# A change to a kernel

A Trainium2 kernel in raw Bass. Each change is traced through the code before it is run; then its result is given, and at the end why.

## The inputs

From the reference program:

~~~python
kernel_name = 'mk_gnn_resnorm_d4_gnn_r32_8f9b25'
~~~

The reference program's inputs, by name, type and shape:

~~~text
x: float32 [50000, 128]
src: int32 [25000]
dst: int32 [25000]
edge_attr_16: float32 [25000, 16]
L0_gnn_W_neigh: float32 [256, 128]
L0_gnn_b_neigh: float32 [128]
L1_gnn_W1: float32 [128, 128]
L1_gnn_W2: float32 [128, 128]
L2_gnn_Wl: float32 [512, 128]
L2_gnn_bl: float32 [512]
L2_gnn_Wr: float32 [512, 128]
L2_gnn_br: float32 [512]
L2_gnn_We: float32 [512, 16]
L2_gnn_att: float32 [4, 128]
L2_gnn_conv_bias: float32 [128]
L2_gnn_g1: float32 [128]
L2_gnn_beta1: float32 [128]
L2_gnn_W1: float32 [256, 128]
L2_gnn_b1: float32 [256]
L2_gnn_W2: float32 [128, 256]
L2_gnn_b2: float32 [128]
L2_gnn_g2: float32 [128]
L2_gnn_beta2: float32 [128]
L3_gnn_W1: float32 [128, 128]
L3_gnn_att_src1: float32 [2, 64]
L3_gnn_att_dst1: float32 [2, 64]
L3_gnn_b1: float32 [128]
L3_gnn_Wsk1: float32 [128, 128]
L3_gnn_bsk1: float32 [128]
L3_gnn_W2: float32 [128, 128]
L3_gnn_att_src2: float32 [2, 64]
L3_gnn_att_dst2: float32 [2, 64]
L3_gnn_b2: float32 [128]
L3_gnn_Wsk2: float32 [128, 128]
L3_gnn_bsk2: float32 [128]
~~~

## The kernel

This version passes the check below. Parts that the changes do not touch are left out, as marked.

~~~python
from contextlib import ExitStack
import numpy as np
import concourse.bass as bass
from concourse import mybir
F32, I32, F16, BF16, U16 = mybir.dt.float32, mybir.dt.int32, mybir.dt.float16, mybir.dt.bfloat16, mybir.dt.uint16
ALU, ACT, AX = mybir.AluOpType, mybir.ActivationFunctionType, mybir.AxisListType
P = 128
D = 128
NODES, EDGES = 50000, 25000
GB = 4
BLOCK = P * GB
SLOT = 4
NB = SLOT * -(-NODES // (SLOT * BLOCK))
NPAD = NB * BLOCK
GC, SLOTS = 7, 4
TURN = GC * SLOTS
# ... lines 17 to 19 left out
ROW = D + 4
HEADS, HD = 4, 4 * D
ATT_IN = 16
WD = 2 + ATT_IN
WS = 2
LOW = 256
HIGH = NPAD // LOW
BIG = 1.0e30
GCN_BETA = (float(np.log(np.float32(1.5))), float(np.log(np.float32(1.25))))
# ... lines 29 to 35 stand in the diff
EQ = EPAD // TILE
EV, FED = 4, 10
TILE_TURN = 40
assert NPAD % LOW == 0 and HIGH <= LOW and J % TURN == 0
assert NPAD % TILE == 0 and TILES % TILE_TURN == 0 and EPAD % TILE == 0 and EQ <= P and J == 2 * EQ and STEPS <= 512
class Phase:
    def __init__(self, nc, name, freed=""):
        self.nc, self.name, self.stack, self.sems = nc, name, ExitStack(), []
        self.freed_names, self.freed = freed.split(), []
    def free_slots(self, engine):
        for sems in self.freed:
            for s in sems:
                engine.sem_inc(s, 1)
    def sb(self, name, shape, dt=F32):
        return self.stack.enter_context(self.nc.sbuf_tensor(f"{self.name}_{name}", shape, dt))
    def ps(self, name, shape, dt=F32):
        return self.stack.enter_context(self.nc.psum_tensor(f"{self.name}_{name}", shape, dt))
    def sem(self, name):
        s = self.nc.alloc_semaphore(f"{self.name}_{name}")
        self.sems.append(s)
        return s
    def __enter__(self):
        return self
    def __exit__(self, *e):
        if e[0] is None:
            self.nc.clear_and_free_semaphores(self.sems)
            self.nc.all_engine_barrier()
        self.stack.close()
class Slots(list):
    base = 0
def slot_sems(ph, name, slots=SLOT):
    sems = Slots(ph.sem(f"{name}{s}") for s in range(slots))
    if name in ph.freed_names:
        sems.base = 1
        ph.freed.append(sems)
    return sems
def done(engine, sems, turn, s, per_turn=1):
    engine.wait_ge(sems[s], (turn + 1) * per_turn + sems.base)
def free(engine, sems, turn, s, per_turn=1):
    assert sems.base == 1
    engine.wait_ge(sems[s], turn * per_turn + 1)
def bank_free(engine, sems, turn, s, per_turn=1, banks=1):
# ... lines 78 to 80 left out
def pass_on(sp, sems, to):
    with sp.Fori(0, TURNS) as turn:
        for s in range(SLOTS):
            done(sp, sems, turn, s, 16 * GC)
            sp.sem_inc(to[s], 1)
class Keep:
    pass
def constants(nc, keep, stack):
    def sb(name, shape, dt=F32):
        return stack.enter_context(nc.sbuf_tensor(name, shape, dt))
    keep.ident, keep.ones = sb("ident", [P, P]), sb("ones", [P, P])
    keep.ident_h, keep.ones_h = sb("ident_h", [P, P], F16), sb("ones_h", [P, P], F16)
    keep.tri_h, keep.iota_h = sb("tri_h", [P, P], F16), sb("iota_h", [P, LOW], F16)
    keep.ones_b, keep.ident_b = sb("ones_b", [P, P], BF16), sb("ident_b", [P, P], BF16)
    keep.eps, keep.minus_half, keep.minus_one = (sb(n, [P, GB]) for n in ("eps", "minus_half", "minus_one"))
    keep.node_of, keep.from_one, keep.chunk_no = sb("node_of", [P, TILE]), sb("from_one", [P, STEPS]), sb("chunk_no", [P, 2])
    with Phase(nc, "const") as ph:
        node_i, from_one_i, chunk_i = ph.sb("node_i", [P, TILE], I32), ph.sb("from_one_i", [P, STEPS], I32), ph.sb("chunk_i", [P, 2], I32)
        iota_i, filled, iota_done = ph.sb("iota_i", [P, LOW], I32), ph.sem("filled"), ph.sem("iota_done")
        shaped = ph.sem("shaped")
        with nc.Block() as block:
            @block.gpsimd
            def _(pool):
                pool.memset(keep.ident[:, :], 0.0).then_inc(filled, 1)
                pool.memset(keep.ones[:, :], 1.0).then_inc(filled, 1)
# ... lines 106 to 108 left out
                pool.iota(from_one_i[:, :], [[1, STEPS]], base=1, channel_multiplier=0).then_inc(iota_done, 1)
                pool.iota(chunk_i[:, :], [[1, 2]], base=1, channel_multiplier=2).then_inc(iota_done, 1)
# ... lines 111 to 129 left out
def sort_pass(nc, keep, name, words, digits, high, load, target):
    with Phase(nc, name, freed="written") as ph:
# ... lines 132 to 149 left out
        loaded, digit_ready = ph.sem("loaded"), ph.sem("digit_ready")
# ... lines 151 to 157 left out
        scattered, written = slot_sems(ph, "scattered", SLOTS), slot_sems(ph, "written", SLOTS)
        with nc.Block() as block:
# ... lines 160 to 167 left out
            def _(dve):
# ... lines 169 to 182 left out
                def hot(turn, s, copied, made):
                    dve.tensor_copy(digs[:, s, :], dig[:, bass.ds(turn * TURN + s * GC, GC)]).then_inc(copied, 1)
# ... lines 185 to 286 left out
    def link(ins):
        n[0] += 1
        ins.then_inc(sem, 1)
        engine.wait_ge(sem, n[0])
# ... lines 291 to 295 left out
    def sb(n, shape, dt=F32):
        return stack.enter_context(nc.sbuf_tensor(f"{name}_{n}", shape, dt))
# ... lines 298 to 315 left out
        after, before = ph.sb("after", [P, 1]), ph.sb("before", [P, 1])
# ... lines 317 to 321 left out
        loaded, chain, preset = ph.sem("loaded"), ph.sem("chain"), ph.sem("preset")
# ... lines 323 to 392 left out
def key_reduce(dve, link, keep, e, kind, heads, values, out, run, diag, cand, whole, ends, spread_ps, diag_ready,
               spread_done, n):
    def flat(a):
# ... lines 396 to 425 left out
class Places:
    def __init__(self, engine, sem, first):
        self.engine, self.sem, self.first, self.n = engine, sem, first, 0
# ... lines 429 to 432 left out
    def wait(self, place):
        self.engine.wait_ge(self.sem, self.first + place)
def edge_sum(nc, keep, name, e, agg, prepare, table=None, fetched=0):
    out_width = agg.shape[1]
    with Phase(nc, name, freed="written") as ph:
# ... lines 438 to 442 left out
        cleared, staged, go = ph.sem("cleared"), ph.sem("staged"), ph.sem("go")
        gathered = slot_sems(ph, "gathered", SLOTS)
        scattered, written = slot_sems(ph, "scattered", SLOTS), slot_sems(ph, "written", SLOTS)
        step, summed = ph.sem("step"), ph.sem("summed")
        carried, fix_in, fix_done, fix_out = ph.sem("carried"), ph.sem("fix_in"), ph.sem("fix_done"), ph.sem("fix_out")
        with nc.Block() as block:
# ... lines 449 to 456 left out
            def _(pool):
                bound = pool.to_reg(NPAD - 1)
                pool.wait_ge(cleared, 2)
                def stage(turn, s, of, to, n):
                    pool.tensor_copy(to[:, s, :], of[:, bass.ds(turn * TURN + s * GC, GC)]).then_inc(staged, 1)
# ... lines 462 to 507 left out
            def _(dve):
                dve.memset(msg[:, :, :, :], 0.0).then_inc(cleared, 1)
                dve.memset(fixed[:, :], 0.0).then_inc(cleared, 1)
                dve.wait_ge(cleared, 1)
                per_turn = SLOTS * (GC + prepare.steps)
                with dve.Fori(0, TURNS) as turn:
                    count = Places(dve, step, turn * per_turn)
                    for s in range(SLOTS):
# ... lines 516 to 519 left out
                        def add_before(k, ready):
                            before = msg[:, s, k - 1, 0:D] if k else msg[:, (s - 1) % SLOTS, GC - 1, 0:D]
                            count.wait(max(ready, add_before.last))
                            add_before.last = count(dve.scalar_tensor_tensor(
                                msg[:, s, k, 0:D], before, e.cont[:, bass.ds(turn * TURN + s * GC + k, 1)],
# ... lines 525 to 527 left out
                        count.wait(count.n)
# ... lines 529 to 535 left out
                pe.wait_ge(summed, TURNS * SLOTS)
                pe.matmul(carry_ps[:, 0:D], e.carry[:, :], msg[:, SLOTS - 1, GC - 1, 0:D], start=True, stop=True)\
                    .then_inc(carried, 1)
def walk_tables(nc, keep, name, rows, words, stack):
    e = Edges()
# ... lines 541 to 547 stand in the diff
        high, low = ph.sb("high", [EQ, TILE], BF16), ph.sb("low", [EQ, TILE], BF16)
        first, starts, seen = ph.sb("first", [EQ, 2]), ph.sb("starts", [EQ, 2]), ph.sb("seen", [EQ, 2])
# ... lines 550 to 556 stand in the diff
        loaded, chain, marked, counted = ph.sem("loaded"), ph.sem("chain"), ph.sem("marked"), ph.sem("counted")
        picked, keyed, turned = ph.sem("picked"), ph.sem("keyed"), ph.sem("turned")
        with nc.Block() as block:
            @block.sync
            def _(sp):
                sp.dma_start(pay[:, :, :], rows.rearrange("(q r) w -> q r w", q=EQ)).then_inc(loaded, 16)
            @block.scalar
            def _(act):
                act.wait_ge(turned, 1)
                act.activation(e.other_i[:, :].rearrange("p (q h) -> p h q", h=2), other_ps[:, :, 0:EQ], ACT.Copy)
            @block.vector
            def _(dve):
# ... lines 569 to 571 left out
                link(dve.tensor_scalar(high_i[:, :], key_i[:, :], LOW.bit_length() - 1, None, ALU.logical_shift_right))
# ... lines 573 to 576 left out
                for h in range(2):
                    dve.tensor_scalar(begun[:, h, :], keep.from_one[0:EQ, :], starts[:, h:h + 1], None, ALU.is_ge)\
                        .then_inc(marked, 1)
                for h in range(2):
                    dve.tensor_scalar(opened[:, h, :], keep.from_one[0:EQ, 0:TILES], seen[:, h:h + 1], None, ALU.is_ge)\
                        .then_inc(marked, 1)
                link(dve.tensor_scalar(low_i[:, :], key_i[:, :], LOW - 1, None, ALU.bitwise_and))
                dve.tensor_copy(high[:, :], high_i[:, :]).then_inc(marked, 1)
                dve.tensor_copy(low[:, :], low_i[:, :]).then_inc(marked, 1)
                dve.wait_ge(counted, 1)
                for h in range(2):
                    dve.tensor_scalar(chosen[:, h, :], begun_ps[0:EQ, 0:STEPS], keep.chunk_no[0:EQ, h:h + 1], None, ALU.is_equal)\
                        .then_inc(picked, 1)
                link(dve.tensor_tensor(tile_off[:, :], begun_ps[:, 0:STEPS], keep.from_one[:, :], ALU.subtract))
# ... lines 591 to 603 stand in the diff
                link(dve.tensor_tensor(tile_off[:, :], tile_off[:, :], high_ps[:, 0:STEPS], ALU.add))
                link(dve.scalar_tensor_tensor(e.krel[:, :], tile_off[:, :], float(TILE), low_ps[:, 0:STEPS], ALU.mult, ALU.add))
            @block.tensor
            def _(pe):
                pe.wait_ge(loaded, 16)
                for h in range(2):
                    ins = pe.transpose(other_ps[:, h, 0:EQ], pay[:, h * P:(h + 1) * P, 1], keep.ident[0:EQ, 0:EQ])
                ins.then_inc(turned, 1)
                pe.wait_ge(marked, 6)
                for h in range(2):
                    pe.matmul(begun_ps[:, 0:STEPS], keep.ones_b[0:EQ, :], begun[:, h, :], start=h == 0, stop=h == 1)
                for h in range(2):
                    ins = pe.matmul(opened_ps[:, 0:TILES], keep.ones_b[0:EQ, :], opened[:, h, :], start=h == 0, stop=h == 1)
                ins.then_inc(counted, 1)
                pe.wait_ge(picked, 2)
                for of, to in ((high, high_ps), (low, low_ps)):
# ... lines 620 to 625 left out
def walk(nc, keep, name, e, rows, table, summed, out, start):
    width, fetched = out.shape[1], table.shape[1]
    with Phase(nc, name) as ph:
# ... lines 629 to 632 left out
        ready, hot_ready, steps_done = ph.sem("ready"), ph.sem("hot_ready"), ph.sem("steps_done")
        begun, taken, cleared = ph.sem("begun"), ph.sem("taken"), ph.sem("cleared")
        stored = [ph.sem(f"stored{k}") for k in range(EV)]
        start.memory(ph)
        with nc.Block() as block:
            @block.gpsimd
            def _(pool):
                def landed(g):
                    pool.wait_ge(got[g % 7], 64 * (g // 7 + 1))
                    pool.sem_inc(ready, 1)
# ... lines 643 to 652 left out
            def _(dve):
                start.prepare(dve, rows)
                with dve.Fori(0, BATCHES // HOTS) as turn:
                    for s in range(HOTS):
                        dve.wait_ge(steps_done, turn * (HOTS * STEPB) + (s + 1) * STEPB)
                        for k in range(STEPB):
                            ins = dve.tensor_scalar(hot[:, s, k, :], keep.node_of[:, :],
                                                    e.krel[:, bass.ds(turn * (HOTS * STEPB) + s * STEPB + k, 1)], None, ALU.is_equal)
                        ins.then_inc(hot_ready, 1)
            @block.tensor
            def _(pe):
                for k in range(RING):
                    ins = pe.matmul(bank[:, k * 512:k * 512 + 2 * width], keep.ident_h[:, :],
                                    keep.iota_h[:, 0:1].broadcast_to([P, 2 * width]), start=True, stop=True)
                ins.then_inc(cleared, 1)
                flat = e.table[:, :, :].rearrange("o b w -> o (b w)")
                with pe.Fori(0, BATCHES // HOTS) as turn:
# ... lines 670 to 683 stand in the diff
                                ins = pe.matmul(bank[:, bass.ds(to * 512 + h * width, summed)], hot[:, s, k, h * P:(h + 1) * P],
                                                rows[:, bass.ds(chunk, 1), 0:summed], start=False, stop=False, skip_group_check=True)
                            ins.then_inc(steps_done, 1)
            @block.scalar
            def _(act):
                def tile_bank(k):
                    return bank[:, k % RING * 512:k % RING * 512 + 2 * width].rearrange("p (h d) -> p h d", h=2)
                for k in range(EV):
                    act.sem_inc(stored[k], 16)
                act.sem_inc(taken, 1)
                act.wait_ge(cleared, 1)
                for k in range(RING - 1):
                    start.begin(act, 0, k, tile_bank(k), False).then_inc(begun, 1)
                act.sem_inc(steps_done, HOTS * STEPB)
                def tiles(turn, last):
                    for k in range(TILE_TURN):
                        if k % 4 == 0:
                            _, v = nc.values_load_multi_w_load_instructions(
                                e.close[0:1, bass.ds(turn * TILE_TURN + k, 4)], engines=[mybir.EngineType.Activation], min_val=0,
                                max_val=STEPS + HOTS * STEPB, skip_runtime_bounds_check_because="walk_tables counts steps")
                        act.wait_ge(stored[k % EV], turn * (16 * TILE_TURN // EV) + 16 * (k // EV + 1))
# ... lines 705 to 707 left out
                        start.begin(act, turn, k + RING - 1, tile_bank(k + RING - 1), last).then_inc(begun, 1)
# ... lines 709 to 712 left out
            def _(sp):
                for k in range(FED):
                    start.load(sp, 0, k)
                def tiles(turn, last):
                    for k in range(TILE_TURN):
                        sp.wait_ge(taken, turn * TILE_TURN + k + 2)
                        sp.dma_start(tile_rows(out, turn, k), ev[:, k % EV, :, :]).then_inc(stored[k % EV], 16)
# ... lines 720 to 724 left out
                for k in range(EV):
                    sp.wait_ge(stored[k], 16 * (TILES // EV + 1))
# ... lines 727 to 746 left out
        self.loaded = [ph.sem(f"loaded{n}") for n in range(FED)]
# ... lines 748 to 770 left out
class PrepareAttention:
# ... lines 772 to 776 left out
    def __call__(self, dve, turn, s, msg, count, add_before):
        cols = bass.ds(turn * TURN + s * GC, GC)
        ready = count(dve.tensor_tensor(
# ... lines 780 to 785 left out
class PrepareGatv2:
    steps = (HEADS - 1) * GC
    def __init__(self, keep, xt, wl, bl_parts, alpha):
        self.keep, self.xt, self.wl, self.bl_parts, self.alpha = keep, xt, wl, bl_parts, alpha
    def start(self, block, ph, msg, cleared, written):
# ... lines 791 to 793 left out
        self.xl_ready, self.used, self.first_head = ph.sem("xl_ready"), ph.sem("used"), ph.sem("first_head")
        @block.scalar
        def _(act):
            def copy(turn, c):
                if c % GC == 0:
                    s = c // GC
                    after(act, self.xl_ready, turn, c, GC + 1, TURN)
                    act.activation(xg[:, s % 2].rearrange("p k n -> p (k n)"),
                                   self.xt[:, bass.ds((turn * TURN + c) * P, GC * P)], ACT.Copy).then_inc(copied, 1)
# ... lines 803 to 813 left out
            act.wait_ge(cleared, 1)
# ... lines 815 to 826 left out
    def __call__(self, dve, turn, s, msg, count, add_before):
        ready = [0] * GC
        def head(k, h):
            c = s * GC + k
            part, weight = self.xl_ps[k][:, h * D:(h + 1) * D], self.alpha[:, h, bass.ds(turn * TURN + c, 1)]
            if h == 1:
                dve.wait_ge(self.first_head, turn * TURN + c + 1)
            else:
                count.wait(ready[k])
            ready[k] = count(dve.scalar_tensor_tensor(msg[:, s, k, 0:D], part, weight, msg[:, s, k, 0:D],
                                                      ALU.mult, ALU.add))
        for k in range(0, GC, 2):
# ... lines 839 to 844 left out
            count.wait(ready[pair[-1]])
            dve.sem_inc(self.used, len(pair))
# ... lines 847 to 853 left out
class Steps:
    def __init__(self, engine, sem, turn, per_turn):
        self.engine, self.sem, self.first, self.per_turn, self.n = engine, sem, turn * per_turn, per_turn, 0
    def __call__(self, ins):
        ins.then_inc(self.sem, 1)
        self.n += 1
    def wait(self):
        self.engine.wait_ge(self.sem, self.first + self.n)
LN_EPS = 1e-05
BANKS = 2
NTURN = NB // SLOT
def norm_sums(dve, aside, r, stats, mv, done):
# ... lines 866 to 868 left out
    aside.wait()
# ... lines 870 to 875 left out
def norm_scale(pool, keep, st, mv, rstd, done):
    st(pool.tensor_tensor(rstd, mv[:, :, 1], keep.eps[:, :], ALU.add))
    st.wait()
    pool.tensor_tensor(rstd, rstd, keep.minus_half[:, :], ALU.pow).then_inc(done, 1)
def norm_shift(pool, keep, st, mv, rstd, shift, done):
    st(pool.tensor_tensor(rstd, mv[:, :, 1], keep.eps[:, :], ALU.add))
    st.wait()
    st(pool.tensor_tensor(rstd, rstd, keep.minus_half[:, :], ALU.pow))
    st.wait()
    st(pool.tensor_tensor(shift, mv[:, :, 0], rstd, ALU.mult))
    st.wait()
    pool.tensor_tensor(shift, shift, keep.minus_one[:, :], ALU.mult).then_inc(done, 1)
# ... lines 888 to 892 left out
def norm_apply(dve, r, mv, rstd, out):
    for g in range(GB):
        ins = dve.tensor_scalar(out[:, g, 0:D], r[:, g, :], mv[:, g, 0:1], rstd[:, g:g + 1], ALU.subtract, ALU.mult)
    return ins
def block_rows(a, turn, s):
    return a.rearrange("(t s p g) d -> t s p g d", s=SLOT, p=P, g=GB)[turn, s] if isinstance(turn, int) else \
        a.rearrange("(t s p g) d -> t s p g d", s=SLOT, p=P, g=GB)[bass.ds(turn, 1), s].squeeze(0)
def pipeline(engine, *stages, per_turn=SLOT, total=NB):
    first = max(lag for lag, _ in stages) // per_turn + 1
    def steps(turn, peeled):
        for s in range(per_turn):
            for lag, fn in stages:
                if not peeled or 0 <= turn * per_turn + s - lag < total:
                    fn(turn + (s - lag) // per_turn, (s - lag) % per_turn)
    for turn in range(first):
        steps(turn, True)
    with engine.Fori(first, total // per_turn) as turn:
        steps(turn, False)
# ... lines 911 to 923 stand in the diff
        xt_ps = [ph.ps(f"xt_ps{q}", [P, GB, P]) for q in range(BANKS)]
        at_ps = [ph.ps(f"at_ps{q}", [P, GB, P]) for q in range(BANKS)]
        y_ps = [ph.ps(f"y_ps{s}", [P, GB, D]) for s in range(SLOT)]
        w_ready = ph.sem("w_ready")
        chain, parts_split, parts_in = ph.sem("chain"), ph.sem("parts_split"), ph.sem("parts_in")
        weights, added = ph.sem("weights"), slot_sems(ph, "added")
        x_in, ag_in = slot_sems(ph, "x_in"), slot_sems(ph, "ag_in")
        stored = slot_sems(ph, "stored")
        turned, moved, y_ready, x1_ready, steps = (
            slot_sems(ph, "turned"), slot_sems(ph, "moved"), slot_sems(ph, "y_ready"), slot_sems(ph, "x1_ready"), ph.sem("steps"))
        sums_ready, rstd_ready, cleared, norm_step = (
            slot_sems(ph, "sums_ready"), slot_sems(ph, "rstd_ready"), ph.sem("cleared"), ph.sem("norm_step"))
        with nc.Block() as block:
            @block.sync
            def _(sp):
                sp.dma_start(wa[:, :], w[0:D, :]).then_inc(weights, 16)
                sp.dma_start(wb[:, :], w[D:2 * D, :]).then_inc(weights, 16)
                sp.dma_start(b[:, :], bias.unsqueeze(0)).then_inc(weights, 16)
                sp.wait_ge(parts_split, 1)
                for i in range(3):
                    for g in range(GB):
                        sp.dma_start(bias_parts[i:i + 1, g, :], bias_part[i][:, :]).then_inc(parts_in, 16)
# ... lines 946 to 962 stand in the diff
                    st(pool.tensor_tensor(rstd[:, s, :], mv[:, s, :, 1], keep.minus_half[:, :], ALU.pow))
                    st.wait()
# ... lines 965 to 971 stand in the diff
                pe.wait_ge(parts_in, 16 * 3 * GB)
                def turn_over(turn, s):
                    done(pe, x_in, turn, s, 16)
                    done(pe, meaned, turn, s)
                    bank_free(pe, moved, turn, s, 2, BANKS)
                    for g in range(GB):
                        pe.transpose(xt_ps[s % BANKS][:, g, :], xs[:, s, g, :], keep.ident[:, :])
                    for g in range(GB):
                        ins = pe.transpose(at_ps[s % BANKS][:, g, :], ag[:, s, g, 0:D], keep.ident[:, :])
                    ins.then_inc(turned[s], 1)
                def product(turn, s):
                    done(pe, moved, turn, s, 2)
                    free(pe, x1_ready, turn, s)
# ... lines 985 to 987 left out
                        ins = pe.matmul(y_ps[s][:, g, :], at[:, s, g, :], wb[:, :], start=False, stop=g == GB - 1,
                                        skip_group_check=True)
                    ins.then_inc(y_ready[s], 1)
                pipeline(pe, (2, product), (0, turn_over))
# ... lines 992 to 1001 stand in the diff
                    done(act, added, turn, s)
                    act.dma_start(block_rows(y1, turn, s), o[:, s]).then_inc(stored[s], 16)
                def move(turn, s):
                    done(act, turned, turn, s)
                    free(act, y_ready, turn, s)
                    act.activation(xt[:, s], xt_ps[s % BANKS][:, :, :], ACT.Copy).then_inc(moved[s], 1)
                    act.activation(at[:, s], at_ps[s % BANKS][:, :, :], ACT.Copy).then_inc(moved[s], 1)
                pipeline(act, (3, apply), (0, move), (3, store))
                for s in range(SLOT):
# ... lines 1011 to 1018 stand in the diff
                split_bf16(dve, link, b[:, :], b_rest[:, :], [p[:, :] for p in bias_part])
                dve.sem_inc(parts_split, 1)
                dve.sem_inc(w_ready, 1)
                def sums(turn, s):
                    st = Steps(dve, steps, turn * SLOT + s, NORM_STEPS + GB)
                    done(dve, y_ready, turn, s)
                    for g in range(GB):
                        ins = dve.bn_stats(stats[:, s, g, :], y_ps[s][:, g, :])
                    st(ins)
                    st.wait()
                    dve.sem_inc(steps, 1)
                    st.n += 1
# ... lines 1031 to 1052 stand in the diff
        near = ph.sb("near", [P, D])
        ys, ag = ph.sb("ys", [P, SLOT, GB, ROW]), ph.sb("ag", [P, SLOT, GB, D])
        t, xp, xt = ph.sb("t", [P, SLOT, GB, D]), ph.sb("xp", [P, SLOT, GB, D]), ph.sb("xt", [P, SLOT, GB, P])
        o, r = ph.sb("o", [P, SLOT, GB, D]), ph.sb("r", [P, SLOT, GB, D])
        stats, mv, rstd = ph.sb("stats", [P, SLOT, GB, 6]), ph.sb("mv", [P, SLOT, GB, 2]), ph.sb("rstd", [P, SLOT, GB])
        shift = ph.sb("shift", [P, SLOT, GB])
# ... lines 1059 to 1061 left out
        y_in, ag_in, stored = slot_sems(ph, "y_in"), slot_sems(ph, "ag_in"), slot_sems(ph, "stored")
        own_ready, xp_ready, turned, moved, y_ready, out_ready = (
            slot_sems(ph, n) for n in ("own_ready", "xp_ready", "turned", "moved", "y_ready", "out_ready"))
        sums_ready, rstd_ready, pool_step, steps = slot_sems(ph, "sums_ready"), slot_sems(ph, "rstd_ready"), ph.sem("pool_step"), ph.sem("steps")
        with nc.Block() as block:
            @block.sync
            def _(sp):
                for to, of in zip((w1, w2), w):
                    sp.dma_start(to[:, :], of).then_inc(weights, 16)
                with sp.Fori(0, NTURN) as turn:
                    used = sp.snap(turn + 1)
                    for s in range(SLOT):
                        sp.wait_ge(sums_ready[s], used)
                        sp.dma_start(ys[:, s], block_rows(y1, turn, s)).then_inc(y_in[s], 16)
                        sp.wait_ge(xp_ready[s], used)
                        sp.dma_start(ag[:, s], block_rows(agg, turn, s)).then_inc(ag_in[s], 16)
            @block.gpsimd
            def _(pool):
                def deviation(turn, s):
# ... lines 1081 to 1083 left out
                    st.wait()
                    st(pool.tensor_tensor(shift[:, s, :], mv[:, s, :, 0], rstd[:, s, :], ALU.mult))
                    st.wait()
                    pool.tensor_tensor(shift[:, s, :], shift[:, s, :], keep.minus_one[:, :], ALU.mult).then_inc(rstd_ready[s], 1)
                pipeline(pool, (4, deviation))
            @block.tensor
            def _(pe):
# ... lines 1091 to 1095 left out
                def turn_over(turn, s):
# ... lines 1097 to 1100 left out
                    ins.then_inc(turned[s], 1)
                def product(turn, s):
# ... lines 1103 to 1106 left out
                    ins.then_inc(y_ready[s], 1)
                pipeline(pe, (2, product), (1, turn_over))
            @block.scalar
            def _(act):
                ph.free_slots(act)
                def own(turn, s):
                    done(act, y_in, turn, s, 16)
                    free(act, xp_ready, turn, s)
                    act.activation(t[:, s], ys[:, s, :, 0:D], ACT.Copy, scale=1.0 / 81.0).then_inc(own_ready[s], 1)
                def apply(turn, s):
                    done(act, rstd_ready, turn, s)
                    free(act, stored, turn, s, 16)
                    norm_act(act, r[:, s], rstd[:, s], shift[:, s], o[:, s]).then_inc(out_ready[s], 1)
                def move(turn, s):
                    done(act, turned, turn, s)
                    free(act, y_ready, turn, s)
                    act.activation(xt[:, s], t_ps[s % BANKS][:, :, :], ACT.Copy).then_inc(moved[s], 1)
                def store(turn, s):
                    done(act, out_ready, turn, s)
                    act.dma_start(block_rows(x2, turn, s), o[:, s]).then_inc(stored[s], 16)
# ... lines 1127 to 1130 left out
            def _(dve):
# ... lines 1132 to 1150 left out
                def sums(turn, s):
# ... lines 1152 to 1155 left out
                    st.wait()
# ... lines 1157 to 1159 left out
                    st.wait()
# ... lines 1161 to 1164 left out
                    st.wait()
                    dve.scalar_tensor_tensor(mv[:, s, :, 1], ys[:, s, :, D], LN_EPS, mv[:, s, :, 1], ALU.mult, ALU.add)\
                        .then_inc(sums_ready[s], 1)
# ... lines 1168 to 1174 left out
ATT_PARTS = ((0, 0), (0, 1), (0, 2), (1, 0), (1, 1), (2, 0))
PARTS_IN = len(ATT_PARTS) * ATT_IN + 3
def gatv2_weights(nc, keep, stack, w):
    g = Keep()
    def sb(name, shape, dt=F32):
        return stack.enter_context(nc.sbuf_tensor(f"gat2_{name}", shape, dt))
    g.wl, g.wr, g.att = sb("wl", [P, HD]), sb("wr", [P, HD]), sb("att", [P, HD])
    g.edge, g.bl_parts = sb("edge", [PARTS_IN, HD], BF16), sb("bl_parts", [3, HD], BF16)
    with Phase(nc, "g2w") as ph:
        both = ph.sb("both", [1, 3, HD])
        part, bias_part = ([ph.sb(f"{n}{i}", [1, HD], BF16) for i in range(3)] for n in ("part", "bias_part"))
        we, we_rest = ph.sb("we", [ATT_IN, HD]), ph.sb("we_rest", [ATT_IN, HD])
        we_part = [ph.sb(f"we_part{i}", [ATT_IN, HD], BF16) for i in range(3)]
        loaded, chain, summed, edge_in, spread = (ph.sem("loaded"), ph.sem("chain"), ph.sem("summed"), ph.sem("edge_in"),
                                                 ph.sem("spread"))
        with nc.Block() as block:
            @block.sync
            def _(sp):
                sp.dma_start(both[0:1, 0, :], w["bl"].unsqueeze(0)).then_inc(loaded, 16)
                sp.dma_start(both[0:1, 1, :], w["br"].unsqueeze(0)).then_inc(loaded, 16)
# ... lines 1195 to 1217 left out
def gatv2_logits(nc, keep, e, g, x, xt, logits):
    with Phase(nc, "lg", freed="turned") as ph:
# ... lines 1220 to 1228 left out
        sums = ph.sb("sums", [P, 2, HEADS, GC])
# ... lines 1230 to 1233 left out
        turned = slot_sems(ph, "turned", SLOTS)
# ... lines 1235 to 1237 left out
        with nc.Block() as block:
# ... lines 1239 to 1291 left out
            def _(dve):
                ones = len(ATT_PARTS) * ATT_IN
                dve.memset(parts[:, :, :, ones:PARTS_IN], 1.0).then_inc(parts_ready, 1)
                def split(turn, c):
# ... lines 1296 to 1301 left out
                    def part(first, count):
# ... lines 1303 to 1320 left out
                def score(turn, c):
# ... lines 1322 to 1325 left out
                    for h in range(HEADS):
                        part = slice(h * D, (h + 1) * D)
# ... lines 1328 to 1335 left out
def softmax(nc, keep, e, heads, logits, out, name, make_logits=None, top=None, total=None):
    with Phase(nc, name) as ph:
        mem = reduce_memory(ph, heads)
        red = ph.sb("red", [P, heads, J])
        chain, ready, done = ph.sem("chain"), ph.sem("ready"), ph.sem("done")
        top = top if top is not None else red[:, :, :]
        with nc.Block() as block:
            @block.vector
            def _(dve):
# ... lines 1345 to 1351 left out
                sums = total if total is not None else red[:, :, :]
# ... lines 1353 to 1365 left out
def gatv2_edges(nc, keep, e, w, x, agg):
    with ExitStack() as stack:
# ... lines 1368 to 1370 left out
        alpha = stack.enter_context(nc.sbuf_tensor("alpha", [P, HEADS, J], F32))
# ... lines 1372 to 1376 left out
        def sb(n, shape):
            return stack.enter_context(nc.sbuf_tensor(f"{name}_{n}", shape, F32))
# ... lines 1379 to 1434 left out
def node_gatv2(nc, keep, x2, agg, w, gat, x3, h3):
    with Phase(nc, "n2", freed="f_ready h_out h_ready y_ready turned3 x3_out turned1 x3_ready scaled2 sums1") as ph:
# ... lines 1437 to 1441 left out
        xs, ag = ph.sb("xs", [P, SLOT, GB, D]), ph.sb("ag", [P, SLOT, GB, D])
# ... lines 1443 to 1445 left out
        shift = [ph.sb(f"shift{i}", [P, SLOT, GB]) for i in range(3)]
        stats = [ph.sb(f"stats{i}", [P, SLOT, GB, 6]) for i in range(3)]
        mv, rstd = [ph.sb(f"mv{i}", [P, SLOT, GB, 2]) for i in range(3)], [ph.sb(f"rstd{i}", [P, SLOT, GB]) for i in range(3)]
# ... lines 1449 to 1453 left out
        x_in, ag_in, x3_out, h_out = (slot_sems(ph, n) for n in ("x_in", "ag_in", "x3_out", "h_out"))
        x_added = slot_sems(ph, "x_added")
        scaled2a = ph.sem("scaled2a")
        added, sums1, rstd1, normed1, scaled1 = (slot_sems(ph, n) for n in ("added", "sums1", "rstd1", "normed1", "scaled1"))
        turned1, moved1, f_ready, gelued, y_ready = (slot_sems(ph, n) for n in ("turned1", "moved1", "f_ready", "gelued", "y_ready"))
# ... lines 1459 to 1464 left out
        with nc.Block() as block, nc.allow_non_contiguous_dma(reason="the FFN's first bias, a column for each half"):
            @block.sync
            def _(sp):
# ... lines 1468 to 1481 left out
                with sp.Fori(0, NTURN) as turn:
                    used = sp.snap(turn + 1)
# ... lines 1484 to 1489 left out
            def _(pool):
# ... lines 1491 to 1498 left out
                def deviation(i, sums, out):
# ... lines 1500 to 1511 left out
            def _(dve):
# ... lines 1513 to 1524 left out
                def wait(sem, turn, s):
                    dve.wait_ge(sem, turn * SLOT + s + 1)
# ... lines 1527 to 1658 left out
        self.hs, self.ag = hs, ag
# ... lines 1660 to 1665 left out
        self.h_in, self.ag_in = slot_sems(ph, "h_in"), slot_sems(ph, "ag_in")
# ... lines 1667 to 1674 left out
        st = Steps(dve, a.steps[0], turn * SLOT + s, a.FIRST_STEPS)
# ... lines 1676 to 1694 left out
        st = Steps(dve, a.steps[1], turn * SLOT + s, a.LAST_STEPS)
# ... lines 1696 to 1712 left out
def node_gat(nc, keep, x3, h3, agg, one, two, s2, h2):
    with Phase(nc, "n3", freed="h_out product_ready r_ready share_ready exps_ready u_ready s_out turned added") as ph:
# ... lines 1715 to 1718 left out
        hs, ag, ho = (ph.sb(n, [P, SLOT, GB, ROW]) for n in ("hs", "ag", "ho"))
# ... lines 1720 to 1723 left out
        x_in, added, turned, moved, r_ready, relued = (slot_sems(ph, n) for n in ("x_in", "added", "turned", "moved", "r_ready", "relued"))
# ... lines 1725 to 1727 left out
        with nc.Block() as block, nc.allow_non_contiguous_dma(reason="two biases, a float on each partition"):
            @block.sync
            def _(sp):
# ... lines 1731 to 1737 left out
                with sp.Fori(0, NTURN) as turn:
                    used = sp.snap(turn + 1)
# ... lines 1740 to 1827 left out
def node_last(nc, keep, s2, h2, agg, out):
    with Phase(nc, "n4", freed="weighed stored share_ready exps_ready u_ready out_ready sums_ready") as ph:
        ss, os, r = (ph.sb(n, [P, SLOT, GB, D]) for n in ("ss", "os", "r"))
        hs, ag = (ph.sb(n, [P, SLOT, GB, ROW]) for n in ("hs", "ag"))
        a = Attend(ph, hs, ag)
        stats, mv, rstd = ph.sb("stats", [P, SLOT, GB, 6]), ph.sb("mv", [P, SLOT, GB, 2]), ph.sb("rstd", [P, SLOT, GB])
        s_in, sums_ready, rstd_ready, out_ready, stored = (slot_sems(ph, n) for n in ("s_in", "sums_ready", "rstd_ready", "out_ready", "stored"))
        shift, own_steps, weighed = ph.sb("shift", [P, SLOT, GB]), ph.sem("own_steps"), slot_sems(ph, "weighed")
        dve_steps, pool_steps = ph.sem("dve_steps"), ph.sem("pool_steps")
        with nc.Block() as block:
            @block.sync
            def _(sp):
                with sp.Fori(0, NTURN) as turn:
                    used = sp.snap(turn + 1)
# ... lines 1842 to 1846 left out
            def _(pool):
                def deviation(turn, s):
# ... lines 1849 to 1860 left out
            def _(dve):
                def sums(turn, s):
# ... lines 1863 to 1887 left out
def find_descents(nc, keep, dst, descents):
    with Phase(nc, "fd") as ph:
# ... lines 1890 to 1892 left out
        loaded, chain, counted, summed, preset = (ph.sem(n) for n in ("loaded", "chain", "counted", "summed", "preset"))
# ... lines 1894 to 1917 left out
        loaded, stored = ph.sem("loaded"), ph.sem("stored")
# ... lines 1919 to 1933 left out
        keep = Keep()
# ... lines 1935 to 1990 left out
~~~

## The check

Each version is built for the chip and then run in the instruction-level simulator with its race detector on. The run must end, and the outputs must be finite and agree with the reference within bounds. A version can fail by a data race, a semaphore race, a deadlock, NaN or inf, wrong values, a read of memory that it has not written, or a refusal by the build. The simulator fills memory that was never written with NaN and refuses most reads of bytes that still belong to an earlier tile. The race detector takes semaphore waits and drains, with what follows from them, as order. Queue order serves between TensorE's matmuls and transposes, except in the row-tile case below; on another engine it does not order a compute instruction's write after an earlier compute instruction's read, whatever the distance. It also counts as data races, when nothing orders them, two engines on one PSUM bank and 32-partition quadrant, reads included; two matmuls from different row tiles of one tiling mode into one bank and quadrant; and two Pool instructions in which different Q7 cores both read or both write the same 16 partitions, the cores being counted from each operand's start partition. A wait on an engine's compute instruction covers its earlier compute instructions. Most reads of SBUF or PSUM bytes last written under another tensor's name are refused, padding included.

## Change 1, to the kernel above

~~~diff
--- before.py
+++ after.py
@@ -29,7 +29,9 @@
 FAR = 65536.0
 TILE = 2 * P
 TILES = NPAD // TILE
-STEPB = 6
+STEPB = 11
+HALF = 6
+WORDS = STEPB + 4
 STEPS = -(-(TILES + J - 1) // (2 * STEPB)) * 2 * STEPB
 BATCHES = STEPS // STEPB
 RING, HOTS = 8, 2
@@ -541,7 +543,7 @@
     def sb(n, shape, dt=F32):
         return stack.enter_context(nc.sbuf_tensor(f"{name}_{n}", shape, dt))
     e.other_i, e.krel = sb("other_i", [P, J], I32), sb("krel", [P, STEPS])
-    e.table, e.close = sb("table", [1, BATCHES, STEPB], I32), sb("close", [1, TILES], U16)
+    e.table, e.close = sb("table", [1, BATCHES, WORDS], I32), sb("close", [1, TILES], U16)
     with Phase(nc, name + "w") as ph:
         pay, key_i = ph.sb("pay", [EQ, TILE, words]), ph.sb("key_i", [EQ, TILE], I32)
         high_i, low_i = ph.sb("high_i", [EQ, TILE], I32), ph.sb("low_i", [EQ, TILE], I32)
@@ -550,7 +552,6 @@
         begun, opened = ph.sb("begun", [EQ, 2, STEPS], BF16), ph.sb("opened", [EQ, 2, TILES], BF16)
         chosen, tile_off = ph.sb("chosen", [EQ, 2, STEPS], BF16), ph.sb("tile_off", [P, STEPS])
         chunk_i, tile_i = ph.sb("chunk_i", [1, BATCHES, STEPB], I32), ph.sb("tile_i", [1, BATCHES, STEPB], I32)
-        tile_s = ph.sb("tile_s", [1, STEPS], I32)
         bank_i, four_i = ph.sb("bank_i", [1, BATCHES, STEPB], I32), ph.sb("four_i", [1, BATCHES, STEPB], I32)
         begun_ps, opened_ps = ph.ps("begun_ps", [P, 512]), ph.ps("opened_ps", [P, 512])
         high_ps, low_ps, other_ps = ph.ps("high_ps", [P, 512]), ph.ps("low_ps", [P, 512]), ph.ps("other_ps", [P, 2, TILE])
@@ -591,13 +592,12 @@
                 flat = [a[:, :, :].rearrange("o b k -> o (b k)") for a in (chunk_i, tile_i)]
                 link(dve.tensor_scalar(flat[0], begun_ps[0:1, 0:STEPS], -1.0, None, ALU.add))
                 link(dve.tensor_scalar(flat[1], tile_off[0:1, :], -1.0, None, ALU.mult))
-                word = [a[:, :, :].rearrange("o b k -> o (b k)") for a in (e.table, bank_i, four_i)]
-                link(dve.tensor_scalar(word[1], flat[1], RING - 1, 24, ALU.bitwise_and, ALU.logical_shift_left))
-                link(dve.tensor_scalar(word[2], flat[0], 2, 8, ALU.logical_shift_right, ALU.logical_shift_left))
-                link(dve.tensor_scalar(tile_s[:, :], flat[1], 16, None, ALU.logical_shift_left))
-                link(dve.tensor_tensor(word[0], flat[0], word[1], ALU.bitwise_or))
-                link(dve.tensor_tensor(tile_s[:, :], tile_s[:, :], word[2], ALU.bitwise_or))
-                link(dve.tensor_tensor(word[0], word[0], tile_s[:, :], ALU.bitwise_or))
+                link(dve.tensor_scalar(bank_i[:, :, :], tile_i[:, :, :], RING - 1, 24, ALU.bitwise_and, ALU.logical_shift_left))
+                link(dve.tensor_scalar(four_i[:, :, :], chunk_i[:, :, :], 2, None, ALU.logical_shift_right))
+                dve.tensor_tensor(e.table[:, :, 0:STEPB], chunk_i[:, :, :], bank_i[:, :, :], ALU.bitwise_or)
+                for n, k in enumerate((HALF - 1, STEPB - 1)):
+                    dve.tensor_scalar(e.table[:, :, STEPB + 2 * n], four_i[:, :, k], 1.0, None, ALU.add)
+                    dve.tensor_scalar(e.table[:, :, STEPB + 2 * n + 1], tile_i[:, :, k], 1.0, None, ALU.add)
                 dve.scalar_tensor_tensor(e.close[:, :], opened_ps[0:1, 0:TILES], float(HOTS * STEPB - 1),
                                          keep.from_one[0:1, 0:TILES], ALU.add, ALU.add)
                 dve.wait_ge(keyed, 1)
@@ -670,14 +670,13 @@
                     for s in range(HOTS):
                         why = "walk_tables counts steps, chunks and tiles"
                         _, word = nc.values_load_multi_w_load_instructions(
-                            flat[0:1, bass.ds(turn * (HOTS * STEPB) + s * STEPB, STEPB)], engines=[mybir.EngineType.PE],
+                            flat[0:1, bass.ds(turn * (HOTS * WORDS) + s * WORDS, WORDS)], engines=[mybir.EngineType.PE],
                             min_val=0, max_val=RING << 24, skip_runtime_bounds_check_because=why)
                         pe.wait_ge(hot_ready, turn * HOTS + s + 1)
                         for k in range(STEPB):
-                            if k % (STEPB // 2) == 0:
-                                until = word[k + STEPB // 2 - 1]
-                                pe.wait_ge(ready, ((until >> 8) & 255) + 1)
-                                pe.wait_ge(begun, ((until >> 16) & 255) + 1)
+                            if k % HALF == 0:
+                                pe.wait_ge(ready, word[STEPB + k // HALF * 2])
+                                pe.wait_ge(begun, word[STEPB + k // HALF * 2 + 1])
                             chunk = nc.s_assert_within(word[k] & 255, 0, J - 1, skip_runtime_bounds_check_because=why)
                             to = nc.s_assert_within(word[k] >> 24, 0, RING - 1, skip_runtime_bounds_check_because=why)
                             for h in range(2):
@@ -911,13 +910,14 @@
     for turn in range(total // per_turn, total // per_turn + first):
         steps(turn, True)
 def node_sage(nc, keep, x, agg, w, bias, y1):
-    with Phase(nc, "n0", freed="turned added stored y_ready x1_ready sums_ready") as ph:
+    with Phase(nc, "n0", freed="turned added stored y_ready x1_ready sums_ready meaned inverted") as ph:
         wa, wb, b, b_rest = ph.sb("wa", [P, D]), ph.sb("wb", [P, D]), ph.sb("b", [1, D]), ph.sb("b_rest", [1, D])
         bias_part, bias_parts = [ph.sb(f"bias_part{i}", [1, D], BF16) for i in range(3)], ph.sb("bias_parts", [3, GB, D], BF16)
         xs, ag = ph.sb("xs", [P, SLOT, GB, D]), ph.sb("ag", [P, SLOT, GB, ROW])
-        shift, q, part = ph.sb("shift", [P, SLOT, GB]), ph.sb("q", [P, SLOT, GB]), ph.sb("part", [P, SLOT, GB])
-        some = ph.sb("some", [P, SLOT, GB])
-        meaned, mean_steps = slot_sems(ph, "meaned"), ph.sem("mean_steps")
+        shift, q, part = ph.sb("shift", [P, SLOT, GB]), ph.sb("q", [P, SLOT, 2, GB]), ph.sb("part", [P, SLOT, GB])
+        rq, ninths = ph.sb("rq", [P, SLOT, 2, GB]), ph.sb("ninths", [P, GB])
+        counted, meaned, inverted = slot_sems(ph, "counted"), slot_sems(ph, "meaned"), slot_sems(ph, "inverted")
+        mean_steps, pool_step = ph.sem("mean_steps"), ph.sem("pool_step")
         o = ph.sb("o", [P, SLOT, GB, ROW])
         xt, at = ph.sb("xt", [P, SLOT, GB, P]), ph.sb("at", [P, SLOT, GB, P])
         stats, mv, rstd = ph.sb("stats", [P, SLOT, GB, 6]), ph.sb("mv", [P, SLOT, GB, 2]), ph.sb("rstd", [P, SLOT, GB])
@@ -946,17 +946,26 @@
                 with sp.Fori(0, NTURN) as turn:
                     used = sp.snap(turn + 1)
                     for s in range(SLOT):
-                        sp.wait_ge(added[s], used)
                         sp.wait_ge(turned[s], used)
                         sp.dma_start(xs[:, s], block_rows(x, turn, s)).then_inc(x_in[s], 16)
                         sp.dma_start(ag[:, s], block_rows(agg, turn, s)).then_inc(ag_in[s], 16)
             @block.gpsimd
             def _(pool):
-                pool.wait_ge(cleared, 1)
+                pool.wait_ge(cleared, 2)
                 def degree(turn, s):
-                    done(pool, meaned, turn, s)
+                    st = Steps(pool, pool_step, turn * SLOT + s, 2)
+                    done(pool, ag_in, turn, s, 16)
+                    free(pool, sums_ready, turn, s)
+                    free(pool, meaned, turn, s)
+                    free(pool, added, turn, s)
+                    pool.tensor_tensor(q[:, s, 0, :], ag[:, s, :, D], keep.ones[:, 0:GB], ALU.add).then_inc(counted[s], 1)
+                    done(pool, counted, turn, s)
+                    st(pool.tensor_tensor(part[:, s, :], q[:, s, 0, :], ninths[:, :], ALU.mult))
+                    st.wait()
+                    st(pool.tensor_tensor(part[:, s, :], part[:, s, :], keep.ones[:, 0:GB], ALU.add))
+                    st.wait()
                     free(pool, stored, turn, s, 16)
-                    pool.tensor_tensor(o[:, s, :, D + 1], part[:, s, :], q[:, s, :], ALU.mult).then_inc(added[s], 1)
+                    pool.tensor_tensor(o[:, s, :, D + 1], part[:, s, :], q[:, s, 0, :], ALU.mult).then_inc(added[s], 1)
                 def deviation(turn, s):
                     st = Steps(pool, norm_step, turn * SLOT + s, 2)
                     done(pool, sums_ready, turn, s)
@@ -965,7 +974,7 @@
                     st(pool.tensor_tensor(shift[:, s, :], mv[:, s, :, 0], rstd[:, s, :], ALU.mult))
                     st.wait()
                     pool.tensor_tensor(shift[:, s, :], shift[:, s, :], keep.minus_one[:, :], ALU.mult).then_inc(rstd_ready[s], 1)
-                pipeline(pool, (3, deviation), (1, degree))
+                pipeline(pool, (0, degree), (3, deviation))
             @block.tensor
             def _(pe):
                 pe.wait_ge(w_ready, 1)
@@ -992,10 +1001,12 @@
             @block.scalar
             def _(act):
                 ph.free_slots(act)
-                act.wait_ge(cleared, 1)
+                act.wait_ge(cleared, 2)
                 def apply(turn, s):
                     done(act, rstd_ready, turn, s)
                     free(act, stored, turn, s, 16)
+                    done(act, meaned, turn, s)
+                    act.activation(o[:, s, :, D], rq[:, s, 0, :], ACT.Copy).then_inc(inverted[s], 1)
                     norm_act(act, y_ps[s], rstd[:, s], shift[:, s], o[:, s]).then_inc(x1_ready[s], 1)
                 def store(turn, s):
                     done(act, x1_ready, turn, s)
@@ -1011,8 +1022,9 @@
                     done(act, stored, NTURN - 1, s, 16)
             @block.vector
             def _(dve):
+                dve.memset(ninths[:, :], 2.0 / 9.0).then_inc(cleared, 1)
                 dve.memset(o[:, :, :, :], 0.0).then_inc(cleared, 1)
-                dve.wait_ge(cleared, 1)
+                dve.wait_ge(cleared, 2)
                 link = linked(dve, chain)
                 dve.wait_ge(weights, 48)
                 link(dve.tensor_tensor(wa[:, :], wa[:, :], keep.ident[:, :], ALU.add))
@@ -1031,22 +1043,19 @@
                     for g in range(GB):
                         st(dve.bn_aggr(mv[:, s, g, :], stats[:, s, g, :]))
                     st.wait()
-                    dve.scalar_tensor_tensor(mv[:, s, :, 1], mv[:, s, :, 1], LN_EPS, q[:, s, :], ALU.add, ALU.mult).then_inc(sums_ready[s], 1)
+                    dve.scalar_tensor_tensor(mv[:, s, :, 1], mv[:, s, :, 1], LN_EPS, q[:, s, 0, :], ALU.add, ALU.mult).then_inc(sums_ready[s], 1)
                 def mean(turn, s):
-                    st = Steps(dve, mean_steps, turn * SLOT + s, 5)
+                    st = Steps(dve, mean_steps, turn * SLOT + s, 2)
                     done(dve, ag_in, turn, s, 16)
-                    free(dve, stored, turn, s, 16)
-                    free(dve, added, turn, s)
-                    st(dve.tensor_scalar(some[:, s, :], ag[:, s, :, D], 1.0, None, ALU.max))
-                    st(dve.tensor_scalar(q[:, s, :], ag[:, s, :, D], 1.0, None, ALU.add))
+                    st(dve.tensor_scalar(q[:, s, 1, :], ag[:, s, :, D], 1.0, None, ALU.max))
                     st.wait()
-                    st(dve.reciprocal(some[:, s, :], some[:, s, :]))
-                    st(dve.reciprocal(o[:, s, :, D], q[:, s, :]))
-                    st(dve.tensor_scalar(part[:, s, :], q[:, s, :], 2.0 / 9.0, 1.0, ALU.mult, ALU.add))
+                    done(dve, counted, turn, s)
+                    free(dve, inverted, turn, s)
+                    st(dve.reciprocal(rq[:, s], q[:, s]))
                     st.wait()
-                    dve.tensor_tensor(ag[:, s, :, 0:D], ag[:, s, :, 0:D], some[:, s, :].unsqueeze(2).broadcast_to([P, GB, D]),
+                    dve.tensor_tensor(ag[:, s, :, 0:D], ag[:, s, :, 0:D], rq[:, s, 1, :].unsqueeze(2).broadcast_to([P, GB, D]),
                                       ALU.mult).then_inc(meaned[s], 1)
-                pipeline(dve, (0, mean), (2, sums))
+                pipeline(dve, (2, sums), (0, mean))
 def node_gcn(nc, keep, y1, agg, w, beta, x2):
     with Phase(nc, "n1", freed="xp_ready turned y_ready sums_ready stored out_ready") as ph:
         w1, w2, wm, mix_t = ph.sb("w1", [P, D]), ph.sb("w2", [P, D]), ph.sb("wm", [P, D]), ph.sb("mix_t", [P, D])
~~~

### Trace

1. Hunks in order.
- Constants: `STEPB` 6→11, new `HALF = 6`, `WORDS = 15`. Touches `STEPS`, `BATCHES`, `hot`, `krel` indices and `steps_done` counts.
- `e.table` becomes `[1, BATCHES, WORDS]`.
- `tile_s` is removed.
- Table arithmetic: `bank_i`, `four_i`, then columns 0:11 and 11..14 of `e.table`.
- `walk` on TensorE loads 15 words and waits at k = 0 and 6 on stored counts.
- `node_sage` declarations: `q` and `rq` `[P, SLOT, 2, GB]`, `ninths`, semaphores `counted`, `inverted`, `pool_step`; `meaned` and `inverted` become freed names.
- sync: the wait on `added` goes. Pool: `degree` computes q and part, and the stage order changes.
- ScalarE: copies `rq` into column D of `o`. VectorE: `cleared` gets two increments, `sums` reads `q[:, s, 0, :]`, `mean` shrinks, and the stage order changes.

2. Sizes. NB = 4·25 = 100, NPAD = 51200, TILES = 200. The asserts J = 2·EQ, J % 28 == 0 and 25000 edges suggest J = 196, EQ = 98 (the defining line is left out). STEPS before: ceil(395/12)·12 = 396. After: ceil(395/22)·22 = 396. The same value, so the padding step is the same. BATCHES = 36, and 18 turns of HOTS = 2. The assert STEPS ≤ 512 holds.

3. Table contents. `flat[0]` (chunk) and `flat[1]` (tile) are linked, so each is complete before `bank_i` and `four_i`, also linked, read them. Then `dve.tensor_tensor(e.table[:, :, 0:STEPB], ...)` and four `tensor_scalar` writes are unlinked. Do they overlap? Columns 0:11, 11, 12, 13, 14 are disjoint. n = 0 stores four+1 and tile+1 of k = 5; n = 1 those of k = 10. The later linked `e.krel` instruction covers the earlier ones, and the phase ends in `all_engine_barrier`. All 15 columns are written. Values: chunk ≤ 195 fits `& 255`; bank ≤ 7 << 24 fits `>> 24`; the add in fp32 acts on values near 201, exact below 2^24 as the Trainium skill's VectorE page has it.

4. Table reads. `bass.ds(turn * 30 + s * 15, 15)`: turn 0 reads 0..14 and 15..29; turn 9 starts at 270; turn 17, s = 1 reads 525..539 of 540. `k % HALF == 0` holds at 0 and 6 only. At 0 the indices are 11 and 12 (step 5's counts); at 6, 13 and 14 (step 10's). Steps 0..5 and 6..10 are covered, because chunk and tile never fall. The old form waited for `((until >> 8) & 255) + 1` on `ready` and `((until >> 16) & 255) + 1` on `begun`, each the same number.

5. Can the longer half deadlock the ring? Seven tiles are begun ahead, and tile k+7 is begun after tile k is taken. A half beginning at tile T can end at T+5 at most, which needs tile T-2 taken. The last step of T-2 precedes the half, so its closing count is reached. The padding step has tile 200 and waits for 201 begun tiles, as before. `e.close` is opened + from_one + 21, matching the credit `act.sem_inc(steps_done, 22)`; maximum 196+200+21 = 417, under 418 and in U16.

6. `hot` reuse. VectorE turn 0 waits for 11 and 22, both given by the credit. Turn 1, s = 0 waits for 33, i.e. TensorE's first 11 steps, which were the readers of slot 0. Turn 17, s = 1 waits for 396, i.e. 374 steps, and the previous use of slot 1 ended at step 374. Holds. Krel's last index is 17·22+11+10 = 395.

7. Space and registers. The shape of `hot` is on a left-out line; at four bytes it grows by 10240 bytes per partition, and the total cannot be formed. TensorE takes 15 loaded words per batch instead of 6, and a word with bound `RING << 24` goes straight into `wait_ge`. The Trainium skill does not say what the builder allows there. This remains a residual risk.

8. `cleared`. Two VectorE memsets increment it. VectorE, ScalarE and Pool all wait for 2, so `ninths` is written before Pool reads it and `o` is zeroed before columns are filled. Its only printed waits are those three.

9. Slot bases. `meaned` and `inverted` are now in `freed`, so `free` finds base 1 and `free_slots(act)` adds 1. TensorE's `done(pe, meaned, 0, s)` waits for 2: the preset and the first mean. `counted` keeps base 0 and is only used with `done`. Could Pool's turn-0 wait for `meaned` ≥ 1 be met by VectorE's increment? That one needs `counted`, which follows Pool's wait. The same holds for `sums_ready` and `inverted`, so each wait has one possible set of increments.

10. `ag` without the wait on `added`. Pool now reads `ag[:, s, :, D]`. The next load needs `turned`, which needs `meaned`, whose multiply follows VectorE's `done(dve, counted, ...)`. The Pool read is ordered before both the in-place multiply and the DMA. `xs` is read by the transposes alone among the printed lines, and `turned` covers them.

11. `q` row 0. Pool's write at turn t has as earlier readers: `sums` (closed by `free(pool, sums_ready)`), the reciprocal (closed by `free(pool, meaned)`), and Pool's two multiplies that read it (closed by `free(pool, added)`, which closes `part` too). `sums` at turn t reads it after mean(t) on the same queue waited for `counted`; at lag 2 against 0, mean(t, s) is issued earlier. Row 1 is written and read on VectorE only, and the reciprocal was waited for by `st.wait()`.

12. `rq`. The reciprocal at turn t overwrites row 0, read by ScalarE, and row 1, read by the previous VectorE multiply. The second is a write after a read on one engine, where queue order does not serve. `free(dve, inverted, turn, s)` waits for ScalarE's copy of turn t-1, which follows `done(act, meaned, ...)`, the increment of that very multiply. Both rows are ordered.

13. `o`. Column D is written by ScalarE after `free(act, stored)`, column D+1 by Pool after its own `free(stored)`. The store waits for `x1_ready`, attached to a later ScalarE instruction than the copy, and for `added`. All operands are fp32 in SBUF, starting at partition 0, legal for ScalarE and Pool.

14. Step counts. `mean`: max gives 1, reciprocal 2, per-turn 2. `degree`: two `st` calls, per-turn 2. `norm_step` is untouched. `sums` keeps its count.

15. Deadlock over stage orders, at step i. Pool degree(i) needs sums(i-4) and stored(i-4), from ScalarE step i-1; deviation(i-3) needs sums(i-3), VectorE step i-1. ScalarE apply(i-3) needs Pool step i. VectorE sums(i-2) needs product(i-2), first on TensorE at step i; mean(i) needs degree(i) and apply(i-4). turn_over(i) needs mean(i); move(i) needs turn_over(i). ScalarE step i thus leans on Pool i and TensorE i, and those on ScalarE i-1 or earlier. No cycle forms, and the prologue is the same chain with missing members.

16. Arithmetic. q = deg+1, part = q·2/9+1, column D+1 = part·q, column D = 1/q, mean scale 1/max(deg,1): identical formulas.

17. Weighing: no printed line yields a race, hang or wrong value. The riskiest new access is the overwrite of `rq` row 1, closed by `free(dve, inverted, turn, s)` through `done(act, meaned, turn, s)`. What remains is builder limits on registers or space from `STEPB = 11`. The forecast is a pass.

Verdict before the run: it passes the check (chance of passing: 80 in 100).

### Result

The version was refused by the build.

~~~text
loaded_wait: it waits on a semaphore against a value that is loaded from memory and that nothing bounds; a chip waits for ever on a negative one: load it with value_load(min_val=, max_val=), which asserts them, or wait against max(value, 0): ['PE_tmp_load_d_table_4486', 'PE_tmp_load_d_table_4487', 'PE_tmp_load_d_table_4488', 'PE_tmp_load_d_table_4489', 'PE_tmp_load_d_table_4796', 'PE_tmp_load_d_table_4797', 'PE_tmp_load_d_table_4798', 'PE
~~~

## Trying a fix

The message refuses TensorE waits against loaded values of the table that nothing bounds. It shows four names, 4486 to 4489, then 4796 to 4798, and is cut. Four is likely the count words of one batch, columns 11 to 14, and the second run the other `s`. The change's `pe.wait_ge(ready, word[...])` and `pe.wait_ge(begun, word[...])` pass them raw. `min_val=0` asserts nothing here, because `skip_runtime_bounds_check_because` drops the check; the old waits were bounded by `& 255`. Step 7 raised this only as a doubt. A repair must make the value provably nonnegative without altering it. The counts are at most 201, so `& 255` keeps each. Masking at the two waits keeps the stored counts; a runtime check would also touch the words that need none.

~~~diff
--- before.py
+++ after.py
@@ -676,6 +676,6 @@
                         for k in range(STEPB):
                             if k % HALF == 0:
-                                pe.wait_ge(ready, word[STEPB + k // HALF * 2])
-                                pe.wait_ge(begun, word[STEPB + k // HALF * 2 + 1])
+                                pe.wait_ge(ready, word[STEPB + k // HALF * 2] & 255)
+                                pe.wait_ge(begun, word[STEPB + k // HALF * 2 + 1] & 255)
                             chunk = nc.s_assert_within(word[k] & 255, 0, J - 1, skip_runtime_bounds_check_because=why)
                             to = nc.s_assert_within(word[k] >> 24, 0, RING - 1, skip_runtime_bounds_check_because=why)
~~~

Both waits now take a masked value between 0 and 255, the kind of bound that the old form carried, and 201 begun tiles still fit, so the counts are unchanged. Two risks remain that this refusal may have hidden: the registers for 15 loaded words plus the masked values, and the space of the larger `hot`. The synchronisation of `node_sage` held in steps 8 to 15, so a pass is likelier than not. Chance of passing: 77 in 100.

The patched version passed the check.

The run confirms the cause: with the two masks the build accepts the waits, and the whole check passes, so neither registers nor space stopped it; the patched version was not run on a chip. The patch cures the fault for the check. For counts of at most 201 it changes no wait value, adds no order and keeps the whole change. It gives up room for counts above 255. No other printed wait needs mending.

## Why change 1 failed

The rule comes from the build's message: a semaphore wait may not take a value loaded from memory that nothing keeps from being negative, because a chip would wait for ever on it. `e.table` is `I32`, so its type gives no such bound. In the kernel before the change `((until >> 8) & 255) + 1` and `((until >> 16) & 255) + 1` held the two waits to 1 to 256, whatever was in memory.

On a chip. The build refuses this version, so no program exists and nothing reaches a chip.

The trace in hindsight. Step 4 is where the fault was passed over. It sets the old form beside the new one and closes with "the same number". That holds for the stored values, but the mask also bounded the wait for any memory content, and the change dropped it.

Step 7 reached the right line, a loaded word that "goes straight into `wait_ge`", and left it as a residual risk, mixed with register count and space. It named the upper bound `RING << 24` and never asked about the sign. The type of `e.table`, the skipped runtime check and the missing `& 255` answer that question. The neighbouring `chunk` line still masks, and `e.close` is `U16`; neither was compared. Step 17 then narrowed what remained to "builder limits on registers or space", which left the unbounded wait value out of the forecast.

J = 196 in step 2 was inferred from the asserts and the edge count, since its defining line is left out, yet the refusal does not depend on it. The patched version keeps the rest of the change, `node_sage` included, and passes, which agrees with the other steps in the simulator only.

To carry over. When a change feeds a loaded word straight to `wait_ge`, check that its type, a mask, a `max(value, 0)` or an asserted bound keeps it from being negative. A `min_val=0` whose runtime check is skipped did not count, and a removed `& 255` may have been the only bound.
